# A change to a kernel

A Trainium2 kernel in raw Bass. Each change is traced through the code before it is run; then its result is given, and at the end why.

## The inputs

From the reference program:

~~~python
kernel_name = 'mk_flamingo_gated_d1_seqx_r2_c6c78f'
~~~

The reference program's inputs, by name, type and shape:

~~~text
x: float32 [8, 512, 512]
ctx_1024: float32 [8, 512, 512]
g_xattn: float32 [1]
g_ffn: float32 [1]
L0_xattn_Wq: float32 [512, 512]
L0_xattn_Wk: float32 [512, 512]
L0_xattn_Wv: float32 [512, 512]
L0_xattn_Wo: float32 [512, 512]
L0_xattn_bo: float32 [512]
L0_ffn_gate_w: float32 [512, 8]
L0_ffn_Wu: float32 [8, 512, 128]
L0_ffn_Wv: float32 [8, 512, 128]
L0_ffn_Wo: float32 [8, 128, 512]
~~~

## The kernel

This version passes the check below. Parts that the changes do not touch are left out, as marked.

~~~python
import concourse.bass as bass
from concourse import mybir
from contextlib import ExitStack
F32 = mybir.dt.float32
F16 = mybir.dt.float16
U32 = mybir.dt.uint32
ALU = mybir.AluOpType
ACT = mybir.ActivationFunctionType
AXX = mybir.AxisListType.X
P = 128
XS = 16.0
WS = 256.0
EPS = 1e-5
LN_CHAIN = 6
class Count:
    def __init__(self, value=0):
        self.value = value
    def take(self, n=1):
        now = self.value
        self.value = now + n
        return now
def since(eng, sem, count):
    if count > 0:
        eng.wait_ge(sem, count)
LN_CONSTANTS = (0.25, -0.5, XS)
def layernorm_factors(pool, link, stats, work, cst, rs, nb, n):
# ... lines 27 to 29 left out
    pool.tensor_tensor(d, col(1), col(4), ALU.subtract)
    pool.tensor_tensor(s, col(1), col(4), ALU.add)
    link(pool.tensor_tensor(m2, col(2), col(5), ALU.add))
    pool.tensor_tensor(a, d, d, ALU.mult)
    pool.tensor_scalar(m2, m2, 1.0 / n, EPS, ALU.mult, ALU.add)
    link(pool.tensor_scalar(s, s, -0.5, None, ALU.mult))
    link(pool.tensor_tensor(a, a, quarter, ALU.mult))
    link(pool.tensor_tensor(v, a, m2, ALU.add))
    link(pool.tensor_tensor(y, v, neg_half, ALU.pow))
    link(pool.tensor_tensor(rs, y, scale, ALU.mult))
    return pool.tensor_tensor(nb, s, rs, ALU.mult)
# ... lines 41 to 72 left out
def layer(nc, x, ctx_in, g1, wq, wk, wv, wo, bo, g2, gate_w, wu, wvf, wof, out, C):
    B, S, D = x.shape
    E, _, R = wu.shape
    HD = 64
    KC = D // P
    TT = S // P
    K = 2
# ... lines 80 to 86 left out
    UR = 2 * P
    ROWS = B * S
    REGION = UR + ROWS
    BE = ROWS // UR
    UNITS = ROWS * K // UR + E - 1
    HEAD = 8
    ROW = HEAD + 2 * D
    RING, XG = 6, 3
# ... lines 95 to 99 left out
    table = nc.dram_tensor("expert_rows", (E * REGION + P, ROW // 2), U32, kind="Internal").ap()
# ... lines 101 to 105 left out
    with ctx:
        sb = lambda name, shape, dt=F32: ctx.enter_context(nc.sbuf_tensor(name, shape, dt))
        ps = lambda name, shape, dt=F32: ctx.enter_context(nc.psum_tensor(name, shape, dt))
        sem = lambda name: ctx.enter_context(nc.semaphore(name))
# ... lines 110 to 127 left out
        Ph = sb("Ph", [P, 2, TT, S], F16)
# ... lines 129 to 131 left out
        second = sb("second_norm", [P, RING * ROW + 4 * D + 2 * D + 4 * D], F16)
        at = Count()
        take = lambda n: second[:, at.take(n):at.value]
        rows = take(RING * ROW).rearrange("p (s c) -> p s c", c=ROW)
        head = rows[:, :, 0:HEAD].bitcast(F32)
        row_part = lambda n, a: rows[:, n % RING, HEAD + a * D:HEAD + (a + 1) * D]
        row_words = rows.bitcast(U32)
        X2 = take(4 * D).bitcast(F32).rearrange("p (k d) -> p k d", k=2)
        xn2 = take(2 * D).bitcast(F32)
        x2T = take(4 * D).rearrange("p (k a c n) -> p k a c n", k=2, a=2, c=KC)
# ... lines 142 to 160 left out
        Wg = (sb("fg_hi", [P, KC, E], F16), sb("fg_lo", [P, KC, E], F16))
        lg = sb("lg", [P, TT, E])
        top = sb("top", [P, TT, 8])
        idx = sb("idx", [P, TT, 8], U32)
        idf = sb("idf", [P, TT, K])
        gap = sb("gap", [P, TT])
        gexp = sb("gexp", [P, TT])
        den = sb("den", [P, TT])
        w12 = sb("w12", [P, TT, K])
        chosen = sb("chosen", [P, TT, K, E])
        both = sb("both", [P, TT, E], F16)
        rk = sb("rank_counts", [P, TT + 1, E])
        rank = sb("rank", [P, TT, E])
        place = sb("place", [P, TT, K, E])
# ... lines 175 to 183 stand in the diff
        ids = sb("row_numbers", [P, 2, K], U32)
        wsel = sb("unit_weights", [P, 4, K])
        wu_s = sb("unit_scales", [P, 2, K])
# ... lines 187 to 194 stand in the diff
        ucmp = p32[:, E * BE:E * BE + UNITS * E].rearrange("p (u e) -> p u e", e=E)
        ucmp2 = p32[:, E * BE + UNITS * E:E * BE + 2 * UNITS * E].rearrange("p (u e) -> p u e", e=E)
        spare = p32[:, E * BE + 2 * UNITS * E:4 * S]
        th, s32 = spare[:, 0:UR], spare[:, UR:2 * UR]
        sT = [spare[:, (2 + a) * UR:(3 + a) * UR].bitcast(F16) for a in range(2)]
        xg = heads[:, 0:XG * K * ROW].rearrange("p (r k c) -> p r k c", r=XG, k=K)
        xg_words = xg.rearrange("p r k c -> p (r k) c").bitcast(U32).rearrange("p (r k) c -> p r k c", k=K)
        xg_head = xg[:, :, :, 0:HEAD].rearrange("p r k c -> p (r k) c").bitcast(F32)
        uT = heads[:, XG * K * ROW:XG * K * ROW + 8 * D].rearrange("p (r a n) -> p r a n", r=2, a=2)
        y_sb = heads[:, XG * K * ROW + 8 * D:XG * K * ROW + 16 * D].bitcast(F32) \
            .rearrange("p (r k d) -> p r k d", r=2, k=K)
        ST = ps("ST", [P, 2, S])
        MX = ps("MX", [P, 2, S])
        PV = ps("PV", [P, 2, 4, P])
        G = ps("G", [P, 2, S])
        U, Vp = MX[:, 0, 0:UR], MX[:, 1, 0:UR]
# ... lines 211 to 228 left out
        chain = sem("vector_chain")
# ... lines 230 to 255 left out
        gw_ld = sem("gate_w_loaded")
        gw_hi = sem("gate_w_hi_written")
        gw_ready = sem("gate_w_ready")
        tanh2_done = sem("f_gate_tanh_done")
        gap_ready = sem("logit_gap_ready")
        exp_ready = sem("gap_exp_ready")
        both_ready = sem("choices_ready")
        outsider_ready = sem("outsider_places_ready")
        outsider_st = sem("outsider_numbers_stored")
        pos_ready = sem("places_ready")
        scattered = [[sem(f"rows_scattered{r}{h}") for h in range(2)] for r in range(2)]
        fw_ld = [sem(f"f_weights_loaded{k}") for k in range(3)]
        fw_hi = sem("f_weight_hi_written")
        fw_lo = sem("f_weight_lo_written")
# ... lines 270 to 275 stand in the diff
        w_sel = sem("unit_scales_ready")
        ids_ready = sem("unit_row_numbers_ready")
        u_filled, v_filled = sem("u_filled"), sem("v_filled")
        tanh_ready, a_done, s_done = sem("tanh_ready"), sem("u_bank_free"), sem("v_bank_free")
        s_hi, s_lo = sem("sT_hi_written"), sem("sT_lo_written")
        y_filled, y_taken = sem("y_tiles_done"), sem("y_tiles_taken")
        added = [sem(f"results_added{r}") for r in range(2)]
        QK_DMAS = 12
        STEPS = B * 4
        PIECES = [(n, e) for n in "uvo" for e in range(0, E, 2)]
        def slot_and_use(g):
            return g % 4, g // 4 + 1
        def spans(w):
            slots = [(TT * w + t) % RING for t in range(TT)]
            cut = slots.index(0) if 0 in slots[1:] else 0
# ... lines 291 to 296 left out
        def _(sp):
# ... lines 298 to 317 left out
            def load_residual(n):
                k = n % 2
                since(sp, x2_st[k], n // 2 * 16)
                since(sp, xn2_ready, 2 * (n - 1))
# ... lines 322 to 333 left out
            def load_piece(i):
                n, e = PIECES[i]
                k = i % 3
                since(sp, fw_st[k], i // 3 * 16)
                if i == 2:
                    sp.wait_ge(w_ready, 3)
                dst = f_raw[k].rearrange("p (c r) -> p c r", r=R if n != "o" else D)
                src = {"u": wu, "v": wvf}[n].rearrange("e d r -> (e d) r")[e * D:(e + 2) * D] if n != "o" \
                    else wof.rearrange("e r d -> (e r) d")[e * R:(e + 2) * R]
                sp.dma_start(dst, src.rearrange("(c p) r -> p c r", p=P)).then_inc(fw_ld[k], 16)
            def store_piece(i):
                n, e = PIECES[i]
                sp.wait_ge(fw_lo, i + 1)
                sp.dma_start(fw_dram[n][:, :, e:e + 2, :].rearrange("p a e d -> p a (e d)"),
                             f_split[i % 3]).then_inc(fw_st[i % 3], 16)
            def load_split(n):
                sp.dma_start(fw_slab[n], fw_dram[n].rearrange("p a e d -> p (a e d)")).then_inc(fw_back[n], 16)
            for t in range(TT):
                load_tile(0, t)
            for n, w in (("q", wq), ("k", wk), ("v", wv)):
                sp.dma_start(stage[n][:], w.rearrange("(c p) n -> p c n", p=P)).then_inc(w_ld[n], 16)
            sp.dma_start(tgbo[:], bo.rearrange("(a n) -> a n", a=1).to_broadcast([P, D])).then_inc(const_ld, 16)
            sp.dma_start(gate[:, 0:1], g1.rearrange("(a n) -> a n", a=1).to_broadcast([P, 1])).then_inc(const_ld, 16)
            sp.dma_start(gate2[:, 0:1], g2.rearrange("(a n) -> a n", a=1).to_broadcast([P, 1])).then_inc(const_ld, 16)
            sp.dma_start(g_stage[:], gate_w.rearrange("(c p) e -> p c e", p=P)).then_inc(gw_ld, 16)
            sp.wait_ge(w_ready, 1)
            sp.dma_start(stage["o"][:], wo.rearrange("(c p) n -> p c n", p=P)).then_inc(w_ld["o"], 16)
            sp.wait_ge(zero_ready, 1)
            zeros = Pl[:].rearrange("p h t s -> p (h t s)")[:, 0:K * ROW].bitcast(U32).unsqueeze(1).to_broadcast([P, E, K * ROW // 2])
            sp.dma_start(table[0:E * REGION].rearrange("(e r) c -> e r c", e=E)[:, 0:UR].rearrange("e (p k) c -> p e (k c)", k=K),
                         zeros).then_inc(prefix_st, 16)
            sp.wait_ge(init_done, 2)
            arrange(-2)
# ... lines 367 to 400 left out
                        sp.wait_ge(fw_st[1], len(PIECES) // 3 * 16)
                        sp.wait_ge(fw_st[2], len(PIECES) // 3 * 16)
                        load_split(n)
                if g == STEPS - 2:
                    sp.wait_ge(filled, use["k", STEPS - 3] + 1)
                    load_split("o")
            for b in range(B):
                for j in range(4):
                    step(b, j)
            for g in range(STEPS, STEPS + 5):
                if g < STEPS + 4:
                    load_residual(g - 4)
                turn(g - 5)
# ... lines 414 to 420 stand in the diff
                    sp.wait_ge(scattered[r][h], B // 2 * 2 * K * 16)
            def unit_rows(s):
                r = s % XG
                if s >= XG:
                    sp.wait_ge(m_filled, 2 * (s - XG) + 2)
                    sp.wait_ge(w_sel, s - XG + 1)
                    sp.wait_ge(ids_ready, s - XG + 1)
                first = sp.value_load(unit_off[0:1, s:s + 1], min_val=0, max_val=E * REGION - UR)
                sp.dma_start(xg_words[:, r], table[bass.ds(first, UR), :].rearrange("(p k) c -> p k c", k=K)) \
                    .then_inc(rows_ld[r], 16)
            for s in range(UNITS):
                unit_rows(s)
            for r in range(2):
                sp.wait_ge(x2_st[r], TILES // 2 * 16)
                sp.wait_ge(added[r], (UNITS + 1 - r) // 2 * 2 * 16)
        @block.gpsimd
        def _(pool):
            links, holds = Count(0), Count(0)
            def link(ins):
                ins.then_inc(pool_chain, 1)
                pool.wait_ge(pool_chain, links.take() + 1)
            def hold():
                since(pool, held, holds.value)
                nc.gpsimd.tensor_tensor(junk[:], C["ones32"][:, 0:1], C["ones32"][:, 0:1], ALU.mult).then_inc(held, 1)
                holds.take()
            def factors(b):
                pool.wait_ge(stats_ready, (b + 1) * TT)
                layernorm_factors(nc.gpsimd, link, stats, work, C["ln"], rs[:], nb[:], D).then_inc(ln_ready, 1)
            def factors2(n):
                k = n % 2
                pool.wait_ge(x2_stat, n + 1)
                v, y, r_, b_ = (ln2[:, k, i:i + 1] for i in range(4))
                link(nc.gpsimd.tensor_scalar(v, mv[:, k, 1:2], EPS, None, ALU.add))
                link(nc.gpsimd.tensor_tensor(y, v, C["ln"][:, 1, 0:1], ALU.pow))
                link(nc.gpsimd.tensor_scalar(r_, y, XS, None, ALU.mult))
                nc.gpsimd.tensor_scalar(b_, mv[:, k, 0:1], r_, -1.0, ALU.mult, ALU.mult).then_inc(ln2_ready, 1)
            def add_bias(n):
                k = n % 2
                pool.wait_ge(x2_ld[k], (n // 2 + 1) * 16)
                nc.gpsimd.tensor_tensor(X2[:, k, :], X2[:, k, :], tgbo[:], ALU.add).then_inc(xb_ready, 1)
            def row_lo(n):
                pool.wait_ge(xn2_ready, 2 * n + 2)
                nc.gpsimd.tensor_tensor(row_part(n, 1), xn2, row_part(n, 0), ALU.subtract).then_inc(row_split, 1)
            def scatter(w, h):
                pool.wait_ge(pos_ready, w + 1)
                hold()
                for t in (2 * h, 2 * h + 1):
                    for k in range(K):
                        c = t * K + k
# ... lines 470 to 481 stand in the diff
            factors(0)
            nc.gpsimd.memset(V[:, :, :, :, HD:HD + 1], 1.0).then_inc(init_done, 1)
            nc.gpsimd.memset(Pl[:], 0.0).then_inc(zero_ready, 1)
            pool.wait_ge(xn_ready, TT)
            factors(1)
            pool.wait_ge(tanh_done, 1)
            nc.gpsimd.tensor_scalar(tgbo[:], tgbo[:], gate[:, 1:2], None, ALU.mult).then_inc(tgbo_ready, 1)
            pool.wait_ge(tgbo_ready, 1)
            pool.wait_ge(prefix_st, 16)
            def step(b, j):
                g = 4 * b + j
                if g >= 5:
                    factors2(g - 5)
                if b:
                    add_bias(g - 4)
                for hh in range(2):
                    hd = b * HB + 2 * j + hh
                    for c in (2, 3):
                        pool.wait_ge(ph_ready, hd * 4 + c + 1)
                        nc.gpsimd.tensor_tensor(Pl[:, hh, c, :], P32[:, c, :], Ph[:, hh, c, :],
                                                ALU.subtract).then_inc(pl_pool, 1)
                    if hh == 0:
                        if g >= 5:
# ... lines 505 to 512 stand in the diff
                for j in range(4):
                    step(b, j)
            for g in range(STEPS, STEPS + 7):
                if g < STEPS + 5:
                    factors2(g - 5)
                if g < STEPS + 4:
                    add_bias(g - 4)
                if g < STEPS + 5:
                    row_lo(g - 5)
                if g % 4 == 2:
                    scatter(g // 4 - 2, 0)
# ... lines 524 to 540 stand in the diff
                        .then_inc(added[s % 2], 16)
            for s in range(UNITS):
                unit(s)
        @block.scalar
        def _(act):
            def bank(name):
                return G[:, use[name] % 2, :]
            def hi_part(name, dst, scale):
                act.wait_ge(filled, use[name] + 1)
                src = bank(name)
                if dst.shape[-1] != S:
                    src = src.rearrange("p (c n) -> p c n", c=dst.shape[1])
                nc.scalar.activation(dst, src, ACT.Copy, scale=scale).then_inc(hi_done, 1)
            def normalise(n):
# ... lines 555 to 560 left out
            def exps(hd, hh, *which):
                for c in which:
                    act.wait_ge(st_filled, hd * 4 + c + 1)
                    since(act, pl_vec if c < 2 else pl_pool, hd * 2 + c % 2 - 1)
                    nc.scalar.activation(P32[:, c, :], ST[:, c % 2, :], ACT.Exp,
                                         scale=0.125 / SC2).then_inc(p_ready, 1)
                    since(act, pv_done, hd - 1)
# ... lines 568 to 587 left out
            def normalise2(n):
                k = n % 2
                act.wait_ge(ln2_ready, n + 1)
                since(act, row_split, n)
# ... lines 592 to 653 left out
                    side(ahead + 1)
            for b in range(B):
                for j in range(4):
                    step(b, j)
            for g in range(STEPS, STEPS + 6):
                if g < STEPS + 4:
                    hi_part(("oT", g - 4), oT[0][:], 1.0)
                if g < STEPS + 5:
                    normalise2(g - 5)
                if g % 4 == 1:
                    gap_exp(g // 4 - 2)
            def unit_hi(s):
                act.wait_ge(m_filled, 2 * s + 1)
                nc.scalar.activation(uT[:, s % 2, 0, :], turned_f[0], ACT.Copy).then_inc(t_hi, 1)
            def results(s):
                r = s % 2
                act.wait_ge(w_sel, s + 1)
                since(act, added[r], s // 2 * 2 * 16)
                for k in range(K):
                    act.wait_ge(y_filled, s * K + k + 1)
                    nc.scalar.activation(y_sb[:, r, k, :], Y[r][k], ACT.Identity,
                                         scale=wu_s[:, r, k:k + 1]).then_inc(y_taken, 1)
            unit_hi(0)
            for s in range(UNITS):
                act.wait_ge(u_filled, s + 1)
                nc.scalar.activation(th, U, ACT.Tanh, scale=0.5 / (XS * WS)).then_inc(tanh_ready, 1)
                if s < UNITS - 1:
                    unit_hi(s + 1)
                act.wait_ge(s_done, s + 1)
                since(act, y_filled, (s - 1) * K)
                nc.scalar.activation(sT[0][:, s % 2 * UR:(s % 2 + 1) * UR], s32, ACT.Copy).then_inc(s_hi, 1)
                if s:
                    results(s - 1)
            results(UNITS - 1)
        @block.vector
        def _(dve):
            links = Count(0)
            def link(ins):
                ins.then_inc(chain, 1)
                dve.wait_ge(chain, links.take() + 1)
            def bank(name):
                return G[:, use[name] % 2, :]
            def lo_part(name, dst, hi_view, scale):
# ... lines 697 to 700 left out
                nc.vector.scalar_tensor_tensor(out=dst, in0=src, scalar=scale, in1=hi_view,
                                               op0=ALU.mult, op1=ALU.subtract).then_inc(evacuated, 1)
# ... lines 703 to 706 left out
            def row_max(n, k, odd):
                dve.wait_ge(mx_filled, n + 1)
                nc.vector.tensor_reduce(out=mx[:, k // TT, k % TT:k % TT + 1], in_=MX[:, (k + odd) % 2, :], axis=AXX,
                                        op=ALU.max).then_inc(mx_taken, 1)
            def negate(n):
                dve.wait_ge(mx_taken, n)
                nc.vector.tensor_scalar(mneg[:], mx[:].rearrange("p h t -> p (h t)"), -1.0 / SC2, SHIFT,
                                        ALU.mult, ALU.add).then_inc(mneg_ready, 1)
# ... lines 715 to 722 left out
            def v_lo(n):
                r, t = n // TT % 2, n % TT
                dve.wait_ge(hi_done, hi_uses["v", n] + 1)
                nc.vector.scalar_tensor_tensor(
                    out=V[:, r, t, :, HD + 1:], in0=bank(("v", n)).rearrange("p (h d) -> p h d", d=HD), scalar=QS,
                    in1=V[:, r, t, :, 0:HD], op0=ALU.mult, op1=ALU.subtract).then_inc(evacuated, 1)
            def head_out(hd, r):
# ... lines 730 to 734 left out
                nc.vector.tensor_tensor(O[r][:, :, h * HD:(h + 1) * HD], PV[:, hh, :, 0:HD],
                                        rec[:, hh, :].unsqueeze(2).to_broadcast([P, TT, HD]),
                                        ALU.mult).then_inc(o_ready, 1)
            def probs_lo(hd, hh, c):
                dve.wait_ge(ph_ready, hd * 4 + c + 1)
                nc.vector.tensor_tensor(Pl[:, hh, c, :], P32[:, c, :], Ph[:, hh, c, :],
                                        ALU.subtract).then_inc(pl_vec, 1)
            def x2_rows(n):
# ... lines 743 to 745 left out
                nc.vector.scalar_tensor_tensor(out=X2[:, k, :], in0=bank(("out", n)), scalar=gate[:, 2:3],
                                               in1=X2[:, k, :], op0=ALU.mult, op1=ALU.add).then_inc(evacuated, 1)
                dve.wait_ge(evacuated, use["out", n] + 1)
                link(nc.vector.bn_stats(row_stats[:], X2[:, k, :]))
                since(dve, ln2_ready, n - 1)
                nc.vector.bn_aggr(mv[:, k, :], row_stats[:]).then_inc(x2_stat, 1)
            def weight_lo(n, k):
                dve.wait_ge(w_hi, k + 1)
                nc.vector.scalar_tensor_tensor(out=W[n][1][:].rearrange("p c n -> p (c n)"),
                                               in0=stage[n][:].rearrange("p c n -> p (c n)"), scalar=WS,
                                               in1=W[n][0][:].rearrange("p c n -> p (c n)"),
                                               op0=ALU.mult, op1=ALU.subtract).then_inc(w_ready, 1)
            def piece_lo(i):
                k = i % 3
                dve.wait_ge(fw_hi, i + 1)
                nc.vector.scalar_tensor_tensor(out=f_split[k][:, 1, :], in0=f_raw[k], scalar=WS,
                                               in1=f_split[k][:, 0, :], op0=ALU.mult, op1=ALU.subtract).then_inc(fw_lo, 1)
            def take_logits(n):
                dve.wait_ge(filled, use["logits", n] + 1)
                nc.vector.tensor_scalar(lg[:, n % TT, :], bank(("logits", n))[:, 0:E], 1.0 / (XS * WS), None,
                                        ALU.mult).then_inc(evacuated, 1)
            def best_two(w):
# ... lines 768 to 771 left out
                since(dve, exp_ready, w)
                nc.vector.tensor_tensor(gap[:], top[:, :, 1:2].rearrange("p t o -> p (t o)"),
                                        top[:, :, 0:1].rearrange("p t o -> p (t o)"), ALU.subtract).then_inc(gap_ready, 1)
# ... lines 775 to 778 left out
                link(nc.vector.tensor_tensor(chosen[:].rearrange("p t k e -> p (t k) e"),
                                             C["iota"][:].unsqueeze(1).to_broadcast([P, TK, E]),
                                             idf[:].rearrange("p t k -> p (t k)").unsqueeze(2).to_broadcast([P, TK, E]),
                                             ALU.is_equal))
                nc.vector.tensor_tensor(both[:], chosen[:, :, 0, :], chosen[:, :, 1, :], ALU.add).then_inc(both_ready, 1)
            def take_ranks(w):
                dve.wait_ge(filled, use["ranks", w] + 1)
                nc.vector.tensor_copy(rk[:].rearrange("p t e -> p (t e)"), bank(("ranks", w))[:, 0:(TT + 1) * E]) \
                    .then_inc(evacuated, 1)
            def places(w):
                dve.wait_ge(exp_ready, w + 1)
                link(nc.vector.tensor_scalar(den[:], gexp[:], 1.0, None, ALU.add))
# ... lines 791 to 793 left out
                nc.vector.tensor_tensor(other, gexp[:], first, ALU.mult)
                link(nc.vector.tensor_tensor(rank[:], rk[:, 0:TT, :], base[:].unsqueeze(1).to_broadcast([P, TT, E]),
                                             ALU.add))
                nc.vector.tensor_tensor(base[:], base[:], rk[:, TT, :], ALU.add)
                for k in range(K):
                    last = nc.vector.tensor_tensor(place[:, :, k, :], chosen[:, :, k, :], rank[:], ALU.mult)
                link(last)
                link(nc.vector.tensor_reduce(pos_f[:], place[:].rearrange("p t k e -> p (t k) e"), AXX, ALU.add))
                for s0, t0, n in spans(w):
                    nc.vector.tensor_scalar(head[:, s0:s0 + n, 1:1 + K], w12[:, t0:t0 + n, :], gate2[:, 2:3], None, ALU.mult)
                    nc.vector.tensor_copy(head[:, s0:s0 + n, 0:1].rearrange("p t o -> p (t o)"),
                                          C["tokid"][:, TT * w + t0:TT * w + t0 + n])
                    nc.vector.tensor_copy(head[:, s0:s0 + n, 3:4], idf[:, t0:t0 + n, 0:1])
                if w >= 2:
                    for h in range(2):
# ... lines 809 to 831 stand in the diff
                                             C["thr"][:].unsqueeze(1).to_broadcast([P, E, BE]), ALU.is_gt))
                link(nc.vector.tensor_reduce(cum[:, 0, :], cmp, AXX, ALU.add))
                for k, d in enumerate((1, 2, 4)):
                    nc.vector.tensor_copy(cum[:, k + 1, 0:d], cum[:, k, 0:d])
                    link(nc.vector.tensor_tensor(cum[:, k + 1, d:E], cum[:, k, d:E], cum[:, k, 0:E - d], ALU.add))
                link(nc.vector.tensor_tensor(ucmp, spread_e(cum[:, 3, :]), spread_u(C["unit_no"][:]), ALU.is_le))
                nc.vector.tensor_reduce(limit, ucmp, AXX, ALU.add)
                link(nc.vector.tensor_tensor(ucmp2, ucmp, spread_e(cum[:, 0, :]), ALU.mult))
# ... lines 840 to 860 stand in the diff
                turned_lo(n)
                weight_lo("qkvo"[n], n)
            dve.wait_ge(init_done, 3)
            for h, row in ((0, HD), (1, 0)):
                nc.vector.memset(K2[row:row + 1, :, h, :], SC2).then_inc(init_done, 1)
            dve.wait_ge(tanh_done, 1)
            nc.vector.tensor_scalar(gate[:, 2:3], gate[:, 1:2], 1.0 / (XS * WS), None, ALU.mult).then_inc(gate_ready, 1)
            dve.wait_ge(tanh2_done, 1)
            nc.vector.tensor_scalar(gate2[:, 2:3], gate2[:, 1:2], 1.0 / (XS * WS), None, ALU.mult).then_inc(gate_ready, 1)
            nc.vector.tensor_copy(base[:], C["start"][:]).then_inc(gate_ready, 1)
            nc.vector.memset(out_head[:], 0.0)
            dve.wait_ge(gate_ready, 3)
            dve.wait_ge(gw_hi, 1)
            nc.vector.scalar_tensor_tensor(out=Wg[1][:], in0=g_stage[:], scalar=WS, in1=Wg[0][:], op0=ALU.mult,
                                           op1=ALU.subtract).then_inc(gw_ready, 1)
# ... lines 876 to 952 left out
                if g < STEPS + 4:
                    lo_part(("oT", g - 4), oT[1][:], oT[0][:], 1.0)
                    x2_rows(g - 4)
                take_logits(g - 6)
                if g % 4 == 1:
                    best_two(g // 4 - 2)
                    take_ranks(g // 4 - 2)
                    places(g // 4 - 2)
            unit_table()
            def unit_lo(s):
                dve.wait_ge(m_filled, 2 * s + 2)
                nc.vector.tensor_copy(uT[:, s % 2, 1, :], turned_f[1]).then_inc(t_lo, 1)
            def unit_weights(s):
# ... lines 966 to 971 stand in the diff
                                                    op0=ALU.not_equal, op1=ALU.mult))
                link(nc.vector.tensor_tensor(wsel[:, 2, :], wsel[:, 0, :], wsel[:, 1, :], ALU.add))
                since(dve, y_taken, (s - 1) * K)
                nc.vector.tensor_tensor(wu_s[:, s % 2, :], wsel[:, 2, :], valid[:, s, :], ALU.mult).then_inc(w_sel, 1)
            unit_lo(0)
            unit_weights(0)
            for s in range(UNITS):
                dve.wait_ge(tanh_ready, s + 1)
                nc.vector.scalar_tensor_tensor(out=th, in0=th, scalar=1.0, in1=U,
                                               op0=ALU.add, op1=ALU.mult).then_inc(a_done, 1)
                if s < UNITS - 1:
                    unit_lo(s + 1)
                dve.wait_ge(a_done, s + 1)
                dve.wait_ge(v_filled, s + 1)
                nc.vector.scalar_tensor_tensor(out=s32, in0=th, scalar=XS * 0.5 / (XS * WS) ** 2,
                                               in1=Vp, op0=ALU.mult, op1=ALU.mult).then_inc(s_done, 1)
                dve.wait_ge(s_hi, s + 1)
                half = slice(s % 2 * UR, (s % 2 + 1) * UR)
                nc.vector.tensor_tensor(sT[1][:, half], s32, sT[0][:, half], ALU.subtract).then_inc(s_lo, 1)
                if s < UNITS - 1:
                    unit_weights(s + 1)
        @block.tensor
        def _(pe):
            def bank(name):
                u = use[name]
                since(pe, evacuated, u - 1)
# ... lines 998 to 1006 left out
            def transposes(name, src):
                g = bank(name)
                for c in range(KC):
                    last = nc.tensor.transpose(g[:, c * P:(c + 1) * P], src[:, c * P:(c + 1) * P], C["ident"][:])
# ... lines 1011 to 1025 left out
            def row_max_scores(g, k):
# ... lines 1027 to 1030 left out
                if k == 1:
                    since(pe, mrow_ready, g)
                else:
                    since(pe, mx_taken, g * (2 * TT) + k - (1 if k > 1 else 0))
                nc.tensor.matmul(MX[:, (k + g) % 2, :], Q1[:, s, h, t * P:(t + 1) * P], K1[:, s, h, :],
                                 start=True, stop=True).then_inc(mx_filled, 1)
            def max_transpose(g):
                pe.wait_ge(mneg_ready, g + 1)
                nc.tensor.transpose(MX[0:2 * TT, g % 2, 0:P], mneg[:], C["ident"][:]).then_inc(mx_filled, 1)
            def scores(b, j, k):
# ... lines 1041 to 1044 left out
                since(pe, ph_ready, n - 1)
# ... lines 1046 to 1049 left out
            def weighted(hd, t):
                r, h, hh = hd // HB % 2, hd % HB, hd % 2
                if t == 0:
                    pe.wait_ge(pl_vec, hd * 2 + 2)
                    pe.wait_ge(pl_pool, hd * 2 + 2)
                    since(pe, o_ready, hd - 1)
# ... lines 1056 to 1077 left out
            def ranks(w):
                g = bank(("ranks", w))
                pe.wait_ge(both_ready, w + 1)
                for t in range(TT + 1):
                    for k in range(min(t + 1, TT)):
                        last = nc.tensor.matmul(g[:, t * E:(t + 1) * E], C["tri"][:] if k == t else C["ones"][:],
                                                both[:, k, :], start=k == 0, stop=k == min(t, TT - 1))
# ... lines 1085 to 1168 left out
            def unit_transposes(s):
                r = s % XG
                pe.wait_ge(rows_ld[r], (s // XG + 1) * 16)
                for a, taken in ((0, t_hi), (1, t_lo)):
                    since(pe, taken, s)
                    for c in range(KC):
                        for k in range(K):
                            last = nc.tensor.transpose(turned_f[a][:, c * UR + k * P:c * UR + (k + 1) * P],
                                                       xg[:, r, k, HEAD + a * D + c * P:HEAD + a * D + (c + 1) * P], C["ident16"][:])
                    last.then_inc(m_filled, 1)
            def up(n, dst, e, s, done):
                parts = [(m, a, c) for c in range(KC) for m, a in PASSES]
                for k, (m, a, c) in enumerate(parts):
                    w = FW[n][m][:, bass.ds(e, 1), c * P:(c + 1) * P].rearrange("p o n -> p (o n)")
                    last = nc.tensor.matmul(dst, w, uT[:, s % 2, a, c * UR:(c + 1) * UR], start=k == 0,
                                            stop=k == len(parts) - 1)
                last.then_inc(done, 1)
            def down(s, e):
                pe.wait_ge(s_lo, s + 1)
                r = s % 2
                for t in range(K):
                    since(pe, y_taken, (s - 2) * K + t + 1)
                    for a, m in PASSES:
                        w = FW["o"][m][:, bass.ds(e, 1), :].rearrange("p o n -> p (o n)")
# ... lines 1193 to 1195 left out
            def expert_of(s):
                return pe.value_load(unit_expert[0:1, s:s + 1], min_val=0, max_val=E - 1)
# ... lines 1198 to 1203 left out
            for s in range(UNITS):
                pe.wait_ge(t_hi, s + 1)
                pe.wait_ge(t_lo, s + 1)
                since(pe, a_done, s)
                up("u", U, e, s, u_filled)
                if s < UNITS - 1:
                    unit_transposes(s + 1)
                since(pe, s_done, s)
# ... lines 1212 to 1215 left out
                if s < UNITS - 1:
                    e = expert_of(s + 1)
            down(UNITS - 1, e_before)
def program(nc, x, ctx_1024, g_xattn, g_ffn, wq, wk, wv, wo, bo, gate_w, wu, wvf, wof, out):
    B, S, D = x.shape
    E = wu.shape[0]
    TT, UR, ROWS = S // P, 2 * P, B * S
    UNITS = ROWS * 2 // UR + E - 1
    with ExitStack() as ctx:
        sb = lambda name, shape, dt=F32: ctx.enter_context(nc.sbuf_tensor(name, shape, dt))
        written = ctx.enter_context(nc.semaphore("constants_written"))
        C = {"ident": sb("identity", [P, P]), "ident16": sb("identity16", [P, P], F16),
             "tri": sb("tri", [P, P], F16), "ones": sb("ones", [P, P], F16),
             "ones32": sb("ones32", [P, 1]), "ln": sb("ln_constants", [P, len(LN_CONSTANTS), TT]),
# ... lines 1230 to 1236 stand in the diff
            def _(dve):
                for k, value in enumerate(LN_CONSTANTS):
                    nc.vector.memset(C["ln"][:, k, :], value)
                nc.vector.memset(C["ones"][:], 1.0)
                dve.wait_ge(written, 3)
                nc.vector.tensor_copy(C["ident16"][:], C["ident"][:])
                nc.vector.tensor_copy(C["tri"][:], above[:])
            @block.gpsimd
            def _(pool):
                iota = lambda z, step, first, per_row: nc.gpsimd.iota(
                    z[:], [[step, z.shape[1]]], base=first, channel_multiplier=per_row,
                    allow_small_or_imprecise_dtypes=True)
                nc.gpsimd.memset(wide[:], 1.0).then_inc(written, 1)
                pool.wait_ge(written, 1)
                nc.gpsimd.affine_select(out=C["ident"][:], in_=wide[:], compare_op=ALU.is_equal, fill=0.0, base=0,
                                        pattern=[[-1, P]], channel_multiplier=1).then_inc(written, 1)
                nc.gpsimd.affine_select(out=above[:], in_=wide[:], compare_op=ALU.is_gt, fill=0.0, base=0,
                                        pattern=[[1, P]], channel_multiplier=-1).then_inc(written, 1)
                iota(C["iota"], 1, 0, 0)
                iota(C["start"], ROWS + UR, UR, 0)
                iota(C["thr"], UR, 0, 0)
                iota(C["unit_no"], 1, 0, 0)
# ... lines 1259 to 1264 stand in the diff
_INS = ["x", "ctx_1024", "g_xattn", "g_ffn", "L0_xattn_Wq", "L0_xattn_Wk", "L0_xattn_Wv", "L0_xattn_Wo",
        "L0_xattn_bo", "L0_ffn_gate_w", "L0_ffn_Wu", "L0_ffn_Wv", "L0_ffn_Wo"]
def kernel(**inputs):
    import numpy as _np
    import concourse.bacc as _bacc
    from concourse import mybir as _mybir
    from concourse.bass_utils import run_bass_kernel_spmd as _run
    nc = _bacc.Bacc("TRN2", target_bir_lowering=False, num_devices=1)
    arrays, args = {}, []
    for name in _INS:
        a = _np.ascontiguousarray(inputs[name])
        arrays[f"in_{name}_dram"] = a
        args.append(nc.dram_tensor(f"in_{name}_dram", a.shape, _mybir.dt.from_np(a.dtype), kind="ExternalInput").ap())
    out = nc.dram_tensor("out_0_dram", (8, 512, 512), _mybir.dt.float32, kind="ExternalOutput").ap()
# ... lines 1279 to 1281 left out
~~~

## The check

Each version is built for the chip and then run in the instruction-level simulator with its race detector on. The run must end, and the outputs must be finite and agree with the reference within bounds. A version can fail by a data race, a semaphore race, a deadlock, NaN or inf, wrong values, a read of memory that it has not written, or a refusal by the build. The simulator fills memory that was never written with NaN and refuses most reads of bytes that still belong to an earlier tile.

## Change 1, to the kernel above

~~~diff
--- before.py
+++ after.py
@@ -175,9 +175,9 @@
         pos_f = sb("pos_f", [P, TK])
         pos_st = sb("pos_staged", [P, 2, TK], U32)
         base = sb("base", [P, E])
-        out_rank = sb("outsider_rank", [P, 2, TT, E])
-        out_pos = sb("outsider_places", [P, TT, E], U32)
-        out_head = sb("outsider_heads", [P, TT, 4])
+        out_rank = sb("outsider_rank", [P, 2, K, E])
+        out_pos = sb("outsider_places", [P, K, E], U32)
+        out_head = sb("outsider_heads", [P, K, 4])
         junk = sb("junk", [P, 1])
         nt = sb("nt", [P, 2, E])
         cum = sb("cum", [P, 4, E])
@@ -187,8 +187,8 @@
         spare_h = Ph[:].rearrange("p h t s -> p (h t s)").bitcast(F32)
         at = Count()
         take = lambda n: spare_h[:, at.take(n):at.value]
-        ue, unit_expert, unit_off = take(UNITS), take(UNITS).bitcast(U32), take(UNITS).bitcast(U32)
-        uw = take(5 * UNITS).rearrange("p (k u) -> p k u", k=5)
+        ue, unit_expert, unit_off, need = (take(UNITS) if k == 0 else take(UNITS).bitcast(U32) for k in range(4))
+        uw = take(7 * UNITS).rearrange("p (k u) -> p k u", k=7)
         valid = take(K * UNITS).rearrange("p (u k) -> p u k", k=K)
         p32 = P32[:].rearrange("p t s -> p (t s)")
         cmp = p32[:, 0:E * BE].rearrange("p (e b) -> p e b", e=E)
@@ -270,6 +270,7 @@
         fw_st = [sem(f"f_weights_stored{k}") for k in range(3)]
         fw_back = {n: sem(f"f{n}_split_loaded") for n in "uvo"}
         table_ready = sem("unit_table_ready")
+        need_ready = sem("needed_adds_ready")
         rows_ld = [sem(f"unit_rows_loaded{r}") for r in range(XG)]
         m_filled = sem("unit_rows_turned")
         t_hi, t_lo = sem("unit_hi_written"), sem("unit_lo_written")
@@ -414,7 +415,7 @@
                 if g < STEPS + 4:
                     store_x2(g - 4)
             sp.wait_ge(table_ready, 2)
-            sp.wait_ge(outsider_st, E * TT * 16)
+            sp.wait_ge(outsider_st, E * K * 16)
             sp.wait_ge(prefix_st, 16)
             for r in range(2):
                 for h in range(2):
@@ -470,12 +471,13 @@
                         nc.gpsimd.indirect_dma_start(table, bass.IndirectOffsetOnAxis(pos_st[:, w % 2, c:c + 1], 0),
                                                      row_words[:, (TT * w + t) % RING, :], None) \
                             .then_inc(scattered[w % 2][h], 16)
-            def name_outsiders(t):
-                if t == 0:
-                    pool.wait_ge(outsider_ready, 1)
+            def name_outsiders(e):
+                pool.wait_ge(outsider_ready, 1)
+                if e == 0:
                     hold()
-                for e in range(E):
-                    nc.gpsimd.indirect_dma_start(table.rearrange("r (q w) -> (r q) w", w=4), bass.IndirectOffsetOnAxis(out_pos[:, t, e:e + 1], 0),
+                for t in range(K):
+                    nc.gpsimd.indirect_dma_start(table.rearrange("r (q w) -> (r q) w", w=4),
+                                                 bass.IndirectOffsetOnAxis(out_pos[:, t, e:e + 1], 0),
                                                  out_head[:, t, :].bitcast(U32), None).then_inc(outsider_st, 16)
             nc.gpsimd.memset(K2, 0.0).then_inc(init_done, 1)
             nc.gpsimd.memset(Q2, 0.0).then_inc(init_done, 1)
@@ -505,8 +507,8 @@
                             row_lo(g - 5)
                         if g >= 10 and j >= 2:
                             scatter(b - 2, j - 2)
-                        if g in (12, 13, 16, 17):
-                            name_outsiders((12, 13, 16, 17).index(g))
+                        if 12 <= g < 28 and j < 2:
+                            name_outsiders((g - 12) // 4 * 2 + j)
                 if j == 3 and b < B - 2:
                     factors(b + 2)
             for b in range(B):
@@ -524,17 +526,17 @@
                     scatter(g // 4 - 2, 1)
             for r in range(2):
                 pool.wait_ge(x2_st[r], TILES // 2 * 16)
+            pool.wait_ge(need_ready, 1)
             def unit(s):
-                r = s % XG
-                pool.wait_ge(rows_ld[r], (s // XG + 1) * 16)
-                since(pool, added[s % 2], s // 2 * 2 * 16)
-                ins = nc.gpsimd.tensor_copy(ids[:, s % 2, :], xg_head[:, r * K:(r + 1) * K, 0:1].rearrange("p k o -> p (k o)"))
-                ins.then_inc(ids_ready, 1)
                 pool.wait_ge(ids_ready, s + 1)
+                if 0 < s < 3:
+                    pool.wait_ge(added[(s - 1) % 2], 2 * 16)
+                if s >= 3:
+                    before = pool.value_load(need[0:1, s:s + 1], min_val=2 * 16, max_val=32 * UNITS)
+                    pool.wait_ge(added[(s - 1) % 2], before)
                 hold()
                 pool.wait_ge(y_taken, K * (s + 1))
-                if s:
-                    pool.wait_ge(added[(s - 1) % 2], ((s - 1) // 2 + 1) * 2 * 16)
+                since(pool, added[s % 2], s // 2 * 2 * 16)
                 for k in range(K):
                     nc.gpsimd.indirect_dma_start(out_rows, bass.IndirectOffsetOnAxis(ids[:, s % 2, k:k + 1], 0),
                                                  y_sb[:, s % 2, k, :], None, compute_op=ALU.add) \
@@ -809,23 +811,22 @@
                         dve.wait_ge(scattered[w % 2][h], w // 2 * 2 * K * 16)
                 nc.vector.tensor_copy(pos_st[:, w % 2], pos_f[:]).then_inc(pos_ready, 1)
             def outsiders():
-                number = C["tokid"][:, 0:TT].unsqueeze(2).to_broadcast([P, TT, E])
+                number = C["tokid"][:, 0:K].unsqueeze(2).to_broadcast([P, K, E])
                 spare_place = C["spare_place"][:].rearrange("p (t e) -> p t e", e=E)
-                list_row = C["start"][:].unsqueeze(1).to_broadcast([P, TT, E])
+                list_row = C["start"][:].unsqueeze(1).to_broadcast([P, K, E])
                 before, good = out_rank[:, 0], out_rank[:, 1]
-                nc.vector.tensor_copy(out_head[:, :, 0:1].rearrange("p t o -> p (t o)"), C["tokid"][:, 0:TT])
-                link(nc.vector.tensor_tensor(before, number, rk[:, 0:TT, :], ALU.subtract))
-                link(nc.vector.tensor_scalar(good, before, float(UR), None, ALU.is_lt))
-                link(nc.vector.tensor_tensor(good, good, both[:], ALU.is_gt))
+                nc.vector.tensor_copy(out_head[:, :, 0:1].rearrange("p t o -> p (t o)"), C["tokid"][:, 0:K])
+                link(nc.vector.tensor_tensor(before, rk[:, 0:K, :], number, ALU.subtract))
+                nc.vector.tensor_scalar(good, both[:, 0:K, :], 1.0, None, ALU.is_lt)
                 link(nc.vector.tensor_tensor(before, before, list_row, ALU.add))
-                link(nc.vector.tensor_scalar(before, before, float(-UR), float(ROW // 8), ALU.add, ALU.mult))
+                link(nc.vector.tensor_scalar(before, before, -1.0, float(ROW // 8), ALU.add, ALU.mult))
                 link(nc.vector.tensor_tensor(before, before, spare_place, ALU.subtract))
                 link(nc.vector.tensor_tensor(before, before, good, ALU.mult))
                 nc.vector.tensor_tensor(out_pos[:], before, spare_place, ALU.add).then_inc(outsider_ready, 1)
             def unit_table():
                 spread_e = lambda z: z.unsqueeze(1).to_broadcast([P, UNITS, E])
                 spread_u = lambda z: z.unsqueeze(2).to_broadcast([P, UNITS, E])
-                before, block_, limit, off, over = (uw[:, k, :] for k in range(5))
+                before, block_, limit, off, over, blocks, flag = (uw[:, k, :] for k in range(7))
                 link(nc.vector.tensor_tensor(nt[:, 0, :], base[:], C["start"][:], ALU.subtract))
                 nc.vector.tensor_scalar(nt[:, 1, :], nt[:, 0, :], float(-UR), None, ALU.add)
                 link(nc.vector.tensor_tensor(cmp, nt[:, 0, :].unsqueeze(2).to_broadcast([P, E, BE]),
@@ -840,21 +841,35 @@
                 link(nc.vector.tensor_reduce(before, ucmp2, AXX, ALU.add))
                 nc.vector.tensor_scalar(ue, limit, float(E - 1), None, ALU.min)
                 link(nc.vector.tensor_tensor(block_, C["unit_no"][:], before, ALU.subtract))
-                link(nc.vector.tensor_tensor(over, limit, ue, ALU.subtract))
                 nc.vector.tensor_copy(unit_expert, ue).then_inc(table_ready, 1)
-                link(nc.vector.scalar_tensor_tensor(out=block_, in0=over, scalar=float(BE), in1=block_,
-                                                    op0=ALU.mult, op1=ALU.add))
+                nc.vector.tensor_tensor(over, limit, ue, ALU.subtract)
                 link(nc.vector.tensor_tensor(ucmp, spread_e(C["iota"][:]), spread_u(ue), ALU.is_equal))
-                nc.vector.tensor_scalar(block_, block_, float(UR), None, ALU.mult)
-                link(nc.vector.tensor_tensor(ucmp2, ucmp, spread_e(nt[:, 1, :]), ALU.mult))
-                link(nc.vector.tensor_reduce(limit, ucmp2, AXX, ALU.add))
+                nc.vector.tensor_scalar(flag, block_, 0.0, None, ALU.is_equal)
+                link(nc.vector.tensor_tensor(ucmp2, ucmp, spread_e(cum[:, 0, :]), ALU.mult))
+                link(nc.vector.tensor_reduce(blocks, ucmp2, AXX, ALU.add))
+                nc.vector.tensor_tensor(ucmp, ucmp, spread_e(nt[:, 1, :]), ALU.mult)
+                link(nc.vector.tensor_tensor(blocks, blocks, flag, ALU.mult))
+                nc.vector.tensor_reduce(limit, ucmp, AXX, ALU.add)
+                link(nc.vector.tensor_tensor(block_, block_, blocks, ALU.add))
+                link(nc.vector.tensor_scalar(block_, block_, -1.0, float(UR), ALU.add, ALU.mult))
                 link(nc.vector.tensor_tensor(limit, limit, block_, ALU.min))
                 link(nc.vector.scalar_tensor_tensor(out=off, in0=ue, scalar=float(REGION), in1=limit,
                                                     op0=ALU.mult, op1=ALU.add))
                 nc.vector.tensor_scalar(unit_off, off, float(UR), None, ALU.add).then_inc(table_ready, 1)
-                link(nc.vector.tensor_tensor(over, block_, limit, ALU.subtract))
-                link(nc.vector.tensor_tensor(valid, C["row_no"][:].unsqueeze(1).to_broadcast([P, UNITS, K]),
-                                             over.unsqueeze(2).to_broadcast([P, UNITS, K]), ALU.is_ge))
+                nc.vector.tensor_tensor(block_, block_, limit, ALU.subtract)
+                step_ = flag[:, 0:UNITS - 1]
+                link(nc.vector.tensor_tensor(step_, off[:, 1:UNITS], off[:, 0:UNITS - 1], ALU.subtract))
+                link(nc.vector.scalar_tensor_tensor(out=block_, in0=over, scalar=float(ROWS), in1=block_,
+                                                    op0=ALU.mult, op1=ALU.add))
+                nc.vector.tensor_tensor(valid, C["row_no"][:].unsqueeze(1).to_broadcast([P, UNITS, K]),
+                                        block_.unsqueeze(2).to_broadcast([P, UNITS, K]), ALU.is_ge)
+                link(nc.vector.tensor_tensor(before[:, 0:UNITS - 1], ue[:, 1:UNITS], ue[:, 0:UNITS - 1], ALU.not_equal))
+                link(nc.vector.tensor_scalar(blocks[:, 0:UNITS - 1], step_, float(-UR), None, ALU.is_gt))
+                link(nc.vector.scalar_tensor_tensor(out=step_, in0=step_, scalar=float(UR), in1=blocks[:, 0:UNITS - 1],
+                                                    op0=ALU.is_lt, op1=ALU.mult))
+                link(nc.vector.tensor_tensor(step_, step_, before[:, 0:UNITS - 1], ALU.max))
+                nc.vector.scalar_tensor_tensor(out=need[:, 1:UNITS], in0=step_, scalar=32.0, in1=C["need"][:, 0:UNITS - 1],
+                                               op0=ALU.mult, op1=ALU.add).then_inc(need_ready, 1)
             for n in range(TT):
                 statistics(n)
             for n in range(TT):
@@ -966,6 +981,8 @@
                 r = s % XG
                 column = lambda i: xg_head[:, r * K:(r + 1) * K, i:i + 1].rearrange("p k o -> p (k o)")
                 dve.wait_ge(rows_ld[r], (s // XG + 1) * 16)
+                since(dve, added[s % 2], s // 2 * 2 * 16)
+                nc.vector.tensor_copy(ids[:, s % 2, :], column(0)).then_inc(ids_ready, 1)
                 nc.vector.scalar_tensor_tensor(out=wsel[:, 0, :], in0=column(3), scalar=ue[:, s:s + 1], in1=column(1),
                                                op0=ALU.is_equal, op1=ALU.mult)
                 link(nc.vector.scalar_tensor_tensor(out=wsel[:, 1, :], in0=column(3), scalar=ue[:, s:s + 1], in1=column(2),
@@ -1230,7 +1247,8 @@
              "iota": sb("expert_numbers", [P, E]), "start": sb("list_starts", [P, E]),
              "thr": sb("block_starts", [P, ROWS // UR]), "unit_no": sb("unit_numbers", [P, UNITS]),
              "tokid": sb("token_numbers", [P, B * TT]), "row_no": sb("window_row_numbers", [P, 2]),
-             "spare_place": sb("spare_places", [P, TT * E])}
+             "spare_place": sb("spare_places", [P, 2 * E]),
+             "need": sb("adds_before", [P, UNITS + 1])}
         with nc.sbuf_tensor("wide_ones", [P, P], F32) as wide, nc.sbuf_tensor("above", [P, P], F32) as above, \
                 nc.Block() as block:
             @block.vector
@@ -1259,6 +1277,8 @@
                 iota(C["tokid"], P, 0, 1)
                 iota(C["row_no"], 1, 0, 2)
                 iota(C["spare_place"], P, E * (ROWS + UR) * ((2 * D + 8) // 8), 1)
+                nc.gpsimd.iota(C["need"][:].rearrange("p (a r) -> p a r", r=2), [[32, (UNITS + 1) // 2], [0, 2]], base=0,
+                               channel_multiplier=0, allow_small_or_imprecise_dtypes=True)
                 nc.gpsimd.memset(C["ones32"][:], 1.0)
                 pool.wait_ge(written, 3)
         layer(nc, x, ctx_1024, g_xattn, wq, wk, wv, wo, bo, g_ffn, gate_w, wu, wvf, wof, out, C)
~~~

### Trace

1. Hunks in order.
 - `out_rank`, `out_pos` and `out_head` shrink from TT to K tiles.
 - `need` (U32) and two more `uw` rows are carved from `spare_h`, over `Ph`.
 - Semaphore `need_ready` is new.
 - SP waits for `outsider_st` at `E * K * 16`.
 - `name_outsiders` takes an expert and runs at eight values of g.
 - Pool's `unit` loses the `ids` copy and gains a register wait on `added`.
 - `outsiders` fills the prefix by another formula.
 - `unit_table` reorders blocks and computes `need`.
 - DVE's `unit_weights` writes `ids` and waits on `added`.
 - `C["spare_place"]` shrinks to 16 columns, and `C["need"]` with its iota is added.

2. Constants. The output shape is (8,512,512), so TT=4, K=2, UR=256, ROWS=4096, REGION=4352 and BE=16. The doubling steps 1, 2, 4 fit E=8. Then UNITS=32+7=39, ROW=1032 and ROW//8=129. STEPS is 32.

3. Carve from `Ph`. The takes are 4*39 + 7*39 + 2*39 = 507 words, and `Ph` holds 2*4*512/2 = 2048. The old extent was 390 words, or 780 halves; the new one is 1014 halves, which still ends inside `Ph[:, 0, 1]`. The same two chunks are involved, so the old lifetimes apply. The other resized tensors shrink by 288 bytes in all, spare places included, against 160 added for `C["need"]`. Space is not in question.

4. Are all outsiders named, once? `12 <= g < 28 and j < 2` gives g=12,13,16,17,20,21,24,25, and `(g - 12) // 4 * 2 + j` gives 0..7. Each call issues two DMAs, so 16 DMAs give 256, which is `E * K * 16`. Each call waits for `outsider_ready`, incremented once by the last op of `outsiders`. Its call site is left out but untouched. The zeroing of the prefix comes before, by `pool.wait_ge(prefix_st, 16)`.

5. Do the new places cover every window? With `tri` strict, `rk` counts chosen tokens before t, so `rk - number` is minus the outsiders before t. The place is `(start - outsiders_before - 1) * 129`: outsiders fill the prefix backward from its last row. With c choosers among tokens 0..255, 256-c rows are named. A window of an expert with nt<256 reads the last 256-nt prefix rows, and c<=nt, so all of these are named with distinct tokens that are absent from the list. That matters because the Trainium skill's DMA page says a repeated index within one accumulating DMA loses an addend. For nt=0 all 256 are named. The largest product, about 4.49M plus 2047, is below 2^24 and exact. Spare places go up to 34816*129+2047, within the P spare rows, and are distinct.

6. DVE order in `outsiders`. `good` is written without a link, but linked ops follow before `before * good`. `both` is F16 with values 0 or 1, so `is_lt 1.0` marks non-choosers. `out_head` was zeroed, so weights are 0.

7. Block order. `block_` 0 becomes blocks-1 and j becomes j-1. For n=3, the unit order is last block, block 0, block 1. Last block: limit is nt-256, the shift is n*256-nt, and valid rows start at list index (n-1)*256. For earlier blocks nt-256 > (n-2)*256, so there is no shift. Each list row is valid exactly once. For n=1 the shift is 256-nt, which leaves nt valid rows. Surplus units have ue=7 and over=1; `over * ROWS + block_` is at least 4096, above every `row_no`, so nothing is valid. Offsets stay at least 7*4352 even with nt=0 (limit -256, then + UR). In bounds.

8. Hazards inside `unit_table`. `ucmp` is rewritten in place after the linked `ucmp2` product has read it; its reduction follows the linked `blocks * flag`. `limit` is overwritten after `over` read it and links passed. `step_` aliases `flag`, last read in that linked product. `block_ - limit` is unlinked, but the linked `step_` subtraction precedes the next use. `before` and `blocks` are reused only after their last readers. `off` and `ue` are linked or followed by links. Every read after a write has a link between.

9. Value of `need`. The iota gives 0,0,32,32,...; `need[s]` is 32*((s-1)//2) plus 32*step. s=3: 32 or 64. s=20: 288 or 320. s=38: 576 or 608. Earlier units of the parity of s-1 number (s-1)//2+1, so step=1 waits for s-1 in full and step=0 for s-3. The bounds 64>=32 and 608<=1248 agree with `value_load`. `need[0]` is unwritten, but only s>=3 is loaded. The pool reads after `pool.wait_ge(need_ready, 1)`.

10. Can two unordered units add to one row? The skill's DMA page says an accumulate that lands between another's read and write is lost. Unit s always waits for s-2 by `since(pool, added[s % 2], s // 2 * 2 * 16)`, and by induction for all older ones except s-1. For s-1, `not_equal` sets the step across experts, where tokens can repeat. Within one expert, windows overlap exactly when -256 < difference < 256, which the two compares detect. For n=2, last block then block 0: the difference is 256-nt, above -256 when nt<512, so it waits; at nt=512 the windows are disjoint. n=3's block 1 overlaps the last block, but that is s-2. Surplus units at the same offset have difference 0 and wait. s=1 and s=2 wait for 32 outright.

11. Can the register wait be met by mixed increments? Unit s-1 issues only after s-3's full count, so at step=0 the value is already reached; at step=1 it is the exact total through s-1. Both DMAs of one unit are needed for 32. Ambiguity is excluded.

12. `ids`. DVE writes slot s%2 after `since(dve, added[s % 2], s // 2 * 2 * 16)`, so the DMAs of s-2 are finished with it. It reads `column(0)` after `rows_ld`. SP reloads the ring slot after `ids_ready` s-XG+1, which DVE now increments. Pool waits `ids_ready` s+1. The fp32-to-U32 copy of [P,2] in SBUF is a legal DVE op.

13. Does DVE's new wait close a cycle? At the end of iteration 1, `unit_weights(2)` needs unit 0's adds: `y_taken` 2 from `results(0)`, in ACT's iteration 1 after `s_hi` 2. That needs `y_filled` from `down(0)`, which needs `s_lo` 1, already given. At a middle iteration s, `unit_weights(s+1)` needs s-1's adds; ACT's `results(s-1)` comes after `s_hi` s+1, which DVE has already awaited, and `down(s-1)` needs `s_lo` s. Pool's unit s-1 needs `ids_ready` s, set earlier. PE's lines 1212 to 1215 are left out, but `e_before` and the final `down(UNITS - 1, e_before)` fit this lag. PE's transposes of s+1 need `t_lo` s+1, given at iteration s-1, and rows that wait only on unit s-2. The last `unit_weights(38)` needs unit 36; the same pattern holds. No cycle.

14. Builder side. The iota writes [P,20,2] with pattern `[[32, 20], [0, 2]]`, and 40 columns divide evenly. The generator yields four names. `wait_ge` with a loaded register value is a form not seen elsewhere in the printed code; the Trainium skill does not say how a builder takes it.

15. Weighing. No fault was found in places, coverage, block arithmetic, slots or waits. The riskiest new access is unit s's accumulate beside unit s-1's, closed by `step_` with the two compares and by the `added[s % 2]` wait for s-2. The remaining doubt is the register-valued wait and how the race detector treats neighbouring accumulates. The forecast is a pass.

Verdict before the run: it passes the check (chance of passing: 82 in 100).

### Result

The version passed the check. It also gave the right result on a Trainium2 chip.

## Why change 1 passed

A near version failed with a data race:

~~~text
RaceCondition: Single-core race (core 0)
READ(Ph) without proper synchronization with prior op WRITE(Ph) which is DVE instruction #1210, but this READ is only synchronized with DVE instructions through #1209.
Prior Instruction I-8482 : DVE TensorScalarPtr wait:S[vector_chain]>=194 out=[dt.float32@Ph_set+351:[[2048, 128], [1, 38]]] in=[dt.float32@Ph_set+390:[[2048, 128], [1, 38]], -256] op0=AluOpType.is_gt reverse0=False op1=AluOpType.bypass reverse1=False apply_transpose=False is_tensor_scalar_addr=False is_scalar_tensor_tensor=False is_tensor_tensor_scan=False negate_second_output=False 
[cut]
~~~

From that version to this one (the hunks that bear on the fault; 6 others are left out):

~~~diff
--- before.py
+++ after.py
@@ -865,5 +865,5 @@
                                         block_.unsqueeze(2).to_broadcast([P, UNITS, K]), ALU.is_ge)
                 link(nc.vector.tensor_tensor(before[:, 0:UNITS - 1], ue[:, 1:UNITS], ue[:, 0:UNITS - 1], ALU.not_equal))
-                nc.vector.tensor_scalar(blocks[:, 0:UNITS - 1], step_, float(-UR), None, ALU.is_gt)
+                link(nc.vector.tensor_scalar(blocks[:, 0:UNITS - 1], step_, float(-UR), None, ALU.is_gt))
                 link(nc.vector.scalar_tensor_tensor(out=step_, in0=step_, scalar=float(UR), in1=blocks[:, 0:UNITS - 1],
                                                     op0=ALU.is_lt, op1=ALU.mult))
~~~

The easiest place to break is the scratch arithmetic of `unit_table`. A DVE op there may read what the DVE op just before it wrote, and only `link` makes it wait on `chain`.

The deciding line is `link(nc.vector.tensor_scalar(blocks[:, 0:UNITS - 1], step_, float(-UR), None, ALU.is_gt))`. The very next op takes `in1=blocks[:, 0:UNITS - 1]`.

The near version has the same line without `link`. Its message names a DVE `is_gt` against -256 with 38 columns, out at `Ph_set+351`, in at `Ph_set+390`. With UNITS = 39, four takes give 156, so `blocks` (index 5) starts at 156 + 195 = 351 and `flag`, which `step_` aliases, at 156 + 234 = 390. The write is I-8482, DVE instruction #1210, and the read is synchronized only through #1209. The message is cut before the reader, so that this is the next `scalar_tensor_tensor` is likely, not printed.

The rule comes from the message and from the Trainium skill's VectorE page: the DRAIN does not make a same-engine read after write safe, and a semaphore removes the stale read. A wrong flag could lower `need` and let two accumulating DMAs overlap; that effect is not run.

The trace in hindsight. Step 8 decided it with "Every read after a write has a link between", which is true of the printed block. It is a blanket claim, though: the `is_gt` write to `blocks` and its immediate reader, the pair the near version broke, are not quoted, and step 15 ranked the accumulate order as riskiest instead.

One false step: step 9 checks the lower bound with "64>=32". The smallest loaded value is 32 (s=3, step 0), equal to `min_val=2 * 16`.

The result settles step 14's doubt about a register-valued `wait_ge`, and step 13's reading of PE lines left out. Step 4 rested on the left-out call site of `outsiders`.

To carry over. When a Vector scratch chain is reordered or gains ops in raw Bass, check each unlinked op against the reader directly after it, by buffer offset and through aliases such as `step_` and `flag`, rather than closing the block with one general statement.
